# DLRM tower: pair dots moved to a three-term float32r split, eight one-hot features, and SBUF buffers shared or shrunk to make room

A Trainium2 kernel in raw Bass, reviewed for correctness before it was run.

## The reference

~~~python
import numpy as np
import jax
import jax.numpy as jnp
def _softmax(x, axis=-1):
    return jax.nn.softmax(x, axis=axis)
def _gelu(x):
    return jax.nn.gelu(x, approximate=True)
def _silu(x):
    return jax.nn.silu(x)
def _sigmoid(x):
    return jax.nn.sigmoid(x)
def _layernorm(x, axis=-1, eps=1e-05):
    m = jnp.mean(x, axis=axis, keepdims=True)
    v = jnp.var(x, axis=axis, keepdims=True)
    return (x - m) / jnp.sqrt(v + eps)
def _scatter_add(tgt, idx, src, axis=0):
    return tgt.at[idx].add(src)
def _segment_sum(src, seg, n):
    return jax.ops.segment_sum(src, seg, n)
kernel_name = 'mk_dlrm_tower_d1_rec_r8_786a94'
def setup_inputs(seed: int=0):
    np.random.seed(seed)
    _w = jnp.asarray
    def _rec_inputs():
        import jax
        import jax.numpy as jnp
        _tk = jax.random.key(seed)
        dense_ctx = jax.random.normal(jax.random.fold_in(_tk, 190), (2048, 16), jnp.float32)
        ids = jnp.stack([jax.random.randint(jax.random.fold_in(_tk, 200 + f), (2048,), 0, v, jnp.int32) for f, v in enumerate([12500, 12500, 125000, 12500, 1000, 1250, 1250, 12500, 1250, 12500, 1250, 1250, 12500, 1000, 1250, 12500, 1250, 12500, 1000, 1000, 1250, 1000, 1000, 1000, 1250, 1250, 1250])], axis=1)
        tbl_0 = 0.05 * jax.random.normal(jax.random.fold_in(_tk, 500 + 0), (12500, 128), jnp.float32)
        tbl_1 = 0.05 * jax.random.normal(jax.random.fold_in(_tk, 500 + 1), (12500, 128), jnp.float32)
        tbl_2 = 0.05 * jax.random.normal(jax.random.fold_in(_tk, 500 + 2), (125000, 128), jnp.float32)
        tbl_3 = 0.05 * jax.random.normal(jax.random.fold_in(_tk, 500 + 3), (12500, 128), jnp.float32)
        tbl_4 = 0.05 * jax.random.normal(jax.random.fold_in(_tk, 500 + 4), (1000, 128), jnp.float32)
        tbl_5 = 0.05 * jax.random.normal(jax.random.fold_in(_tk, 500 + 5), (1250, 128), jnp.float32)
        tbl_6 = 0.05 * jax.random.normal(jax.random.fold_in(_tk, 500 + 6), (1250, 128), jnp.float32)
        tbl_7 = 0.05 * jax.random.normal(jax.random.fold_in(_tk, 500 + 7), (12500, 128), jnp.float32)
        tbl_8 = 0.05 * jax.random.normal(jax.random.fold_in(_tk, 500 + 8), (1250, 128), jnp.float32)
        tbl_9 = 0.05 * jax.random.normal(jax.random.fold_in(_tk, 500 + 9), (12500, 128), jnp.float32)
        tbl_10 = 0.05 * jax.random.normal(jax.random.fold_in(_tk, 500 + 10), (1250, 128), jnp.float32)
        tbl_11 = 0.05 * jax.random.normal(jax.random.fold_in(_tk, 500 + 11), (1250, 128), jnp.float32)
        tbl_12 = 0.05 * jax.random.normal(jax.random.fold_in(_tk, 500 + 12), (12500, 128), jnp.float32)
        tbl_13 = 0.05 * jax.random.normal(jax.random.fold_in(_tk, 500 + 13), (1000, 128), jnp.float32)
        tbl_14 = 0.05 * jax.random.normal(jax.random.fold_in(_tk, 500 + 14), (1250, 128), jnp.float32)
        tbl_15 = 0.05 * jax.random.normal(jax.random.fold_in(_tk, 500 + 15), (12500, 128), jnp.float32)
        tbl_16 = 0.05 * jax.random.normal(jax.random.fold_in(_tk, 500 + 16), (1250, 128), jnp.float32)
        tbl_17 = 0.05 * jax.random.normal(jax.random.fold_in(_tk, 500 + 17), (12500, 128), jnp.float32)
        tbl_18 = 0.05 * jax.random.normal(jax.random.fold_in(_tk, 500 + 18), (1000, 128), jnp.float32)
        tbl_19 = 0.05 * jax.random.normal(jax.random.fold_in(_tk, 500 + 19), (1000, 128), jnp.float32)
        tbl_20 = 0.05 * jax.random.normal(jax.random.fold_in(_tk, 500 + 20), (1250, 128), jnp.float32)
        tbl_21 = 0.05 * jax.random.normal(jax.random.fold_in(_tk, 500 + 21), (1000, 128), jnp.float32)
        tbl_22 = 0.05 * jax.random.normal(jax.random.fold_in(_tk, 500 + 22), (1000, 128), jnp.float32)
        tbl_23 = 0.05 * jax.random.normal(jax.random.fold_in(_tk, 500 + 23), (1000, 128), jnp.float32)
        tbl_24 = 0.05 * jax.random.normal(jax.random.fold_in(_tk, 500 + 24), (1250, 128), jnp.float32)
        tbl_25 = 0.05 * jax.random.normal(jax.random.fold_in(_tk, 500 + 25), (1250, 128), jnp.float32)
        tbl_26 = 0.05 * jax.random.normal(jax.random.fold_in(_tk, 500 + 26), (1250, 128), jnp.float32)
        _rk = jax.random.fold_in(_tk, 7)
        W_top1 = 0.0521996 * jax.random.normal(jax.random.fold_in(_tk, 801), (367, 512), jnp.float32)
        W_top2 = 0.0441942 * jax.random.normal(jax.random.fold_in(_tk, 802), (512, 256), jnp.float32)
        W_top3 = 0.0625 * jax.random.normal(jax.random.fold_in(_tk, 803), (256, 1), jnp.float32)
        b_top1 = jnp.zeros((512,), jnp.float32)
        b_top2 = jnp.zeros((256,), jnp.float32)
        return (dense_ctx, ids, tbl_0, tbl_1, tbl_2, tbl_3, tbl_4, tbl_5, tbl_6, tbl_7, tbl_8, tbl_9, tbl_10, tbl_11, tbl_12, tbl_13, tbl_14, tbl_15, tbl_16, tbl_17, tbl_18, tbl_19, tbl_20, tbl_21, tbl_22, tbl_23, tbl_24, tbl_25, tbl_26, W_top1, b_top1, W_top2, b_top2, W_top3)
    dense_ctx, ids, tbl_0, tbl_1, tbl_2, tbl_3, tbl_4, tbl_5, tbl_6, tbl_7, tbl_8, tbl_9, tbl_10, tbl_11, tbl_12, tbl_13, tbl_14, tbl_15, tbl_16, tbl_17, tbl_18, tbl_19, tbl_20, tbl_21, tbl_22, tbl_23, tbl_24, tbl_25, tbl_26, W_top1, b_top1, W_top2, b_top2, W_top3 = _rec_inputs()
    def _L0_rec_setup():
        import jax, jax.numpy as jnp
        import numpy as np
        def _tri_indices(num_feas):
            return np.array([i * num_feas + j for j in range(1, num_feas) for i in range(j)], dtype=np.int32)
        key = jax.random.key(seed)
        batch, num_feas, embed_dim = (2048, 27, 128)
        inputs = jax.random.normal(key, (batch, num_feas, embed_dim), dtype=jnp.float32)
        return {'inputs': inputs, 'num_feas': num_feas}
    _L0_rec_all = _L0_rec_setup()
    _L0_rec_in = {k: v for k, v in _L0_rec_all.items() if k in ()}
    del _L0_rec_all
    return {'dense_ctx': dense_ctx, 'ids': ids, 'tbl_0': tbl_0, 'tbl_1': tbl_1, 'tbl_2': tbl_2, 'tbl_3': tbl_3, 'tbl_4': tbl_4, 'tbl_5': tbl_5, 'tbl_6': tbl_6, 'tbl_7': tbl_7, 'tbl_8': tbl_8, 'tbl_9': tbl_9, 'tbl_10': tbl_10, 'tbl_11': tbl_11, 'tbl_12': tbl_12, 'tbl_13': tbl_13, 'tbl_14': tbl_14, 'tbl_15': tbl_15, 'tbl_16': tbl_16, 'tbl_17': tbl_17, 'tbl_18': tbl_18, 'tbl_19': tbl_19, 'tbl_20': tbl_20, 'tbl_21': tbl_21, 'tbl_22': tbl_22, 'tbl_23': tbl_23, 'tbl_24': tbl_24, 'tbl_25': tbl_25, 'tbl_26': tbl_26, 'W_top1': W_top1, 'b_top1': b_top1, 'W_top2': W_top2, 'b_top2': b_top2, 'W_top3': W_top3}
def reference(dense_ctx, ids, tbl_0, tbl_1, tbl_2, tbl_3, tbl_4, tbl_5, tbl_6, tbl_7, tbl_8, tbl_9, tbl_10, tbl_11, tbl_12, tbl_13, tbl_14, tbl_15, tbl_16, tbl_17, tbl_18, tbl_19, tbl_20, tbl_21, tbl_22, tbl_23, tbl_24, tbl_25, tbl_26, W_top1, b_top1, W_top2, b_top2, W_top3):
    import jax
    import jax.numpy as jnp
    def _L0_rec_ref(inputs, num_feas):
        import jax, jax.numpy as jnp
        import numpy as np
        def _tri_indices(num_feas):
            return np.array([i * num_feas + j for j in range(1, num_feas) for i in range(j)], dtype=np.int32)
        dot = jnp.einsum('bnd,bmd->bnm', inputs, inputs)
        idx = jnp.asarray(_tri_indices(num_feas))
        flat = dot.reshape(inputs.shape[0], num_feas * num_feas)
        return flat[:, idx]
    e = jnp.stack([tbl_0[ids[:, 0]], tbl_1[ids[:, 1]], tbl_2[ids[:, 2]], tbl_3[ids[:, 3]], tbl_4[ids[:, 4]], tbl_5[ids[:, 5]], tbl_6[ids[:, 6]], tbl_7[ids[:, 7]], tbl_8[ids[:, 8]], tbl_9[ids[:, 9]], tbl_10[ids[:, 10]], tbl_11[ids[:, 11]], tbl_12[ids[:, 12]], tbl_13[ids[:, 13]], tbl_14[ids[:, 14]], tbl_15[ids[:, 15]], tbl_16[ids[:, 16]], tbl_17[ids[:, 17]], tbl_18[ids[:, 18]], tbl_19[ids[:, 19]], tbl_20[ids[:, 20]], tbl_21[ids[:, 21]], tbl_22[ids[:, 22]], tbl_23[ids[:, 23]], tbl_24[ids[:, 24]], tbl_25[ids[:, 25]], tbl_26[ids[:, 26]]], axis=1)
    z = _L0_rec_ref(e, 27)
    z = z.reshape(z.shape[0], -1)
    h = jnp.concatenate([z, dense_ctx], axis=1)
    h = jnp.maximum(h @ W_top1 + b_top1, 0.0)
    h = jnp.maximum(h @ W_top2 + b_top2, 0.0)
    y = h @ W_top3
    return y
_drawn_inputs = setup_inputs
def setup_inputs(seed=0):
    import zlib
    import numpy as np
    out = dict(_drawn_inputs(seed))
    spreads = {'b_top1': (0.0, 0.1), 'b_top2': (0.0, 0.1)}
    factors = {}
    for name, (base, spread) in spreads.items():
        noise = np.random.default_rng([zlib.crc32(name.encode()), seed]).standard_normal(out[name].shape)
        drawn = base * np.exp(spread * noise) if base else spread * noise
        out[name] = jnp.asarray(drawn.astype(out[name].dtype))
    for name, factor in factors.items():
        out[name] = (out[name] * factor).astype(out[name].dtype)
    return out
~~~

## The kernel before

This version passed the check below.

~~~python
from contextlib import ExitStack
import concourse.bass as bass
from concourse import mybir
P = 128
F32 = mybir.dt.float32
F32R = mybir.dt.float32r
I32 = mybir.dt.int32
ONE_HOT = (4, 13, 18, 19, 20, 21, 22, 23, 24)
ROWS_PER_CHUNK = 125
ALU = mybir.AluOpType
ACT = mybir.ActivationFunctionType
def dlrm_tower(nc, dense, ids, idsT, tables, w1, b1, w2, b2, w3, y):
    B, FEATS = ids.shape
    D = tables[0].shape[1]
    DENSE = dense.shape[1]
    H1, H2 = w2.shape
    FLAT = w1.shape[0]
    PAIRS = FEATS * (FEATS - 1) // 2
    assert D == P and FLAT == PAIRS + DENSE
    TILE = P
    TT = 4
    BLOCK = TILE * TT
    BLOCKS = B // BLOCK
    ROWS = 32
    J = P // ROWS
    G = BLOCK // J
    GT = TILE // J
    N = FEATS - 1
    PER_BANK = 4
    GATHERED = [f for f in range(FEATS) if f not in ONE_HOT]
    GF = len(GATHERED)
    QUADS = -(-GF // PER_BANK)
    HALF = BLOCK // 2
    HT = HALF // TILE
    O = len(ONE_HOT)
    R = ROWS_PER_CHUNK
    CHUNKS = [tables[f].shape[0] // R for f in ONE_HOT]
    MAXC = max(CHUNKS)
    GROUP = MAXC // 2
    SLOTS = 4
    GH = 2 * O
    O_FIRST = (O + 1) // 2
    STEPS = O + HT * QUADS
    STAGES = 4
    assert all(tables[f].shape[0] == R * c and c % 2 == 0 for f, c in zip(ONE_HOT, CHUNKS))
    assert 2 * GH % SLOTS == 0 and 2 * STEPS % 2 == 0
    UNIT = 2 * PER_BANK
    UNITS = GT // UNIT
    ZB = -(-N // PER_BANK)
    KC = -(-FLAT // P)
    C1 = H1 // P
    C2 = H2 // P
    def quad(q):
        return GATHERED[q * PER_BANK:(q + 1) * PER_BANK]
    assert all(quad(q)[-1] - quad(q)[0] == len(quad(q)) - 1 for q in range(QUADS))
    def group_chunks(o, i):
        return range(i * CHUNKS[o] // 2, (i + 1) * CHUNKS[o] // 2)
    def one_hot_step(o):
        return o if o < O_FIRST else o + QUADS
    def quad_step(t, q):
        return O_FIRST + q if t == 0 else O + QUADS + q
    ctx = ExitStack()
    with ctx:
        def sb(name, shape, dt=F32):
            return ctx.enter_context(nc.sbuf_tensor(name, shape, dt))
        def ps(name, shape):
            return ctx.enter_context(nc.psum_tensor(name, shape, F32))
        def sem(name):
            return ctx.enter_context(nc.semaphore(name))
        idx = sb("idx", [P, TT, FEATS], I32)
        emb = sb("emb", [P, 2, GF, D])
        tbl_parts = sb("tbl_parts", [R, 2, sum(CHUNKS), D], F32R)
        ids_rows = sb("ids_rows", [R, O, HALF], I32)
        one_hot = sb("one_hot", [R, SLOTS, GROUP, HALF], F32R)
        row_i = sb("row_i", [R, MAXC], I32)
        row_of = sb("row_of", [R, MAXC])
        embT = sb("embT", [P, 2, TILE, ROWS])
        gram = sb("gram", [P, N, G])
        flat = sb("flat", [P, J, FLAT])
        flatT = sb("flatT", [P, KC, BLOCK])
        h1T = sb("h1T", [P, C1, BLOCK])
        h2T = sb("h2T", [P, C2, BLOCK])
        y_sb = sb("y_sb", [1, BLOCK])
        w1_sb = sb("w1_sb", [P, KC, H1])
        w2_sb = sb("w2_sb", [P, C1, H2])
        w3_sb = sb("w3_sb", [P, C2])
        b1_sb = sb("b1_sb", [P, C1])
        b2_sb = sb("b2_sb", [P, C2])
        ident = sb("ident", [P, P])
        gram_flat = gram[0:R, :, :].rearrange("p n g -> p (n g)")
        stage = [gram_flat[:, 0:MAXC * D], gram_flat[:, MAXC * D:2 * MAXC * D],
                 h1T[0:R, :, :].rearrange("p c n -> p (c n)")[:, 0:MAXC * D],
                 flatT[0:R, :, :].rearrange("p c n -> p (c n)")[:, 0:MAXC * D]]
        part_at = [sum(CHUNKS[:o]) for o in range(O)]
        embT_ps = [ps(f"embT_ps{i}", [P, 512]) for i in range(2)]
        gram_ps = [ps(f"gram_ps{i}", [P, 2, 512]) for i in range(2)]
        late_ps = [ps(f"late_ps{i}", [P, 512]) for i in range(2)]
        ident_zeroed = sem("ident_zeroed")
        ident_ready = sem("ident_ready")
        pad_zeroed = sem("pad_zeroed")
        weights_loaded = sem("weights_loaded")
        idx_loaded = [sem(f"idx_loaded{t}") for t in range(TT)]
        gathered = [[sem(f"gathered{b}_{q}") for q in range(QUADS)] for b in range(2)]
        gather_allowed = sem("gather_allowed")
        turned = sem("turned")
        rows_numbered = sem("rows_numbered")
        row_of_ready = sem("row_of_ready")
        staged = [sem(f"staged{i}") for i in range(STAGES)]
        high_ready = sem("high_ready")
        low_ready = sem("low_ready")
        ids_loaded = [sem(f"ids_loaded{o}") for o in range(O)]
        one_hot_built = sem("one_hot_built")
        one_hot_used = sem("one_hot_used")
        embT_ready = sem("embT_ready")
        dotted = sem("dotted")
        gram_ready = sem("gram_ready")
        z_turned = sem("z_turned")
        flat_ready = sem("flat_ready")
        dense_loaded = sem("dense_loaded")
        flat_turned = sem("flat_turned")
        flatT_ready = sem("flatT_ready")
        h1_summed = sem("h1_summed")
        h1_ready = sem("h1_ready")
        h2_summed = sem("h2_summed")
        h2_ready = sem("h2_ready")
        y_summed = sem("y_summed")
        y_ready = sem("y_ready")
        y_stored = sem("y_stored")
        block = ctx.enter_context(nc.Block())
        def each_block(eng, body):
            body(0)
            with eng.Fori(1, BLOCKS) as s:
                body(s)
        def first(s):
            return isinstance(s, int) and s == 0
        @block.sync
        def _(sp):
            def load_idx(s, t):
                if not first(s):
                    sp.wait_ge(turned, QUADS * (TT * (s - 1) + t + 1))
                sp.dma_start(idx[:, t, :], ids[bass.ds(s * BLOCK + t * TILE, TILE), :]).then_inc(idx_loaded[t], 16)
            def load_ids(s, half):
                for o, f in enumerate(ONE_HOT):
                    if not (first(s) and half == 0):
                        sp.wait_ge(one_hot_built, GH * (2 * s + half - 1) + 2 * (o + 1))
                    src = idsT[f:f + 1, bass.ds(s * BLOCK + half * HALF, HALF)].to_broadcast([R, HALF])
                    sp.dma_start(ids_rows[:, o, :], src).then_inc(ids_loaded[o], 16)
            def load_dense(s):
                if not first(s):
                    sp.wait_ge(flat_turned, KC * s)
                src = dense[bass.ds(s * BLOCK, BLOCK), :].rearrange("(g j) f -> g j f", j=J)
                sp.dma_start(flat[:, :, PAIRS:FLAT], src).then_inc(dense_loaded, 16)
            load_idx(0, 0)
            load_ids(0, 0)
            for t in range(1, TT):
                load_idx(0, t)
            for k in range(KC):
                rows = min(P, FLAT - k * P)
                sp.dma_start(w1_sb[0:rows, k, :], w1[k * P:k * P + rows, :]).then_inc(weights_loaded, 16)
            sp.dma_start(w2_sb[:, :, :], w2.rearrange("(k p) n -> p k n", p=P)).then_inc(weights_loaded, 16)
            sp.dma_start(w3_sb[:, :], w3).then_inc(weights_loaded, 16)
            sp.dma_start(b1_sb[:, :], b1).then_inc(weights_loaded, 16)
            sp.dma_start(b2_sb[:, :], b2).then_inc(weights_loaded, 16)
            load_dense(0)
            load_ids(0, 1)
            with sp.Fori(1, BLOCKS) as s:
                for half in range(2):
                    for t in range(half * HT, (half + 1) * HT):
                        load_idx(s, t)
                    load_ids(s, half)
                load_dense(s)
        @block.gpsimd
        def _(pool):
            pool.memset(ident[:, :], 0.0).then_inc(ident_zeroed, 1)
            pool.wait_ge(ident_zeroed, 1)
            pool.affine_select(out=ident[:, :], in_=ident[:, :], compare_op=ALU.not_equal, fill=1.0, base=0,
                               pattern=[[-1, P]], channel_multiplier=1).then_inc(ident_ready, 1)
            pool.iota(row_i[:, :], pattern=[[R, MAXC]], base=0, channel_multiplier=1).then_inc(rows_numbered, 1)
            def gathers(s):
                for t in range(TT):
                    pool.wait_ge(idx_loaded[t], 16 * (s + 1))
                    for q in range(QUADS):
                        if not (first(s) and t < 2):
                            pool.wait_ge(turned, QUADS * (TT * s + t - 2) + q + 1)
                        pool.sem_inc(gather_allowed, 1)
                        for i, f in enumerate(quad(q)):
                            pool.indirect_dma_start(
                                emb[:, t % 2, q * PER_BANK + i, :], None, tables[f][:, :],
                                bass.IndirectOffsetOnAxis(ap=idx[:, t, f:f + 1], axis=0),
                            ).then_inc(gathered[t % 2][q], 16)
            each_block(pool, gathers)
        @block.tensor
        def _(pe):
            pe.wait_ge(ident_ready, 1)
            pe.wait_ge(pad_zeroed, 2)
            def bank_free(s, half, step):
                if not (first(s) and half == 0 and step < 2):
                    pe.wait_ge(embT_ready, STEPS * (2 * s + half) + step - 1)
            def read_one_hot(s, half, o):
                step = one_hot_step(o)
                bank_free(s, half, step)
                out = embT_ps[(half * STEPS + step) % 2][:, 0:HALF]
                if first(s) and half == 0:
                    pe.wait_ge(low_ready, o + 1)
                for i in range(2):
                    k = 2 * o + i
                    pe.wait_ge(one_hot_built, GH * (2 * s + half) + k + 1)
                    for c, chunk in enumerate(group_chunks(o, i)):
                        for part in range(2):
                            last = pe.matmul(out, tbl_parts[:, part, part_at[o] + chunk, :],
                                             one_hot[:, (half * GH + k) % SLOTS, c, :],
                                             start=(chunk == 0 and part == 0),
                                             stop=(chunk == CHUNKS[o] - 1 and part == 1))
                    last.then_inc(one_hot_used, 1)
            def turn(s, t):
                half = t // HT
                for q in range(QUADS):
                    step = quad_step(t % HT, q)
                    pe.wait_ge(gathered[t % 2][q], 16 * len(quad(q)) * (2 * s + t // 2 + 1))
                    bank_free(s, half, step)
                    for i in range(len(quad(q))):
                        last = pe.transpose(embT_ps[(half * STEPS + step) % 2][:, i * P:(i + 1) * P],
                                            emb[:, t % 2, q * PER_BANK + i, :], ident[:, :])
                    last.then_inc(turned, 1)
            def dots(s, t):
                for u in range(UNITS):
                    if not (first(s) and t == 0 and u < 2):
                        pe.wait_ge(gram_ready, UNITS * (TT * s + t) + u - 1)
                    for i in range(UNIT):
                        c = (u * UNIT + i) * J
                        o = gram_ps[u % 2][:, i // PER_BANK, (i % PER_BANK) * J * N:(i % PER_BANK + 1) * J * N]
                        last = pe.matmul(o, embT[:, t % 2, c:c + J, :], embT[:, t % 2, c:c + J, 1:FEATS],
                                         start=True, stop=True)
                    last.then_inc(dotted, 1)
            def turn_dots(s):
                pe.wait_ge(gram_ready, UNITS * TT * (s + 1))
                if not first(s):
                    pe.wait_ge(y_ready, s)
                for z in range(ZB):
                    if z >= 2:
                        pe.wait_ge(flat_ready, ZB * s + z - 1)
                    for i, n in enumerate(range(z * PER_BANK, min(N, (z + 1) * PER_BANK))):
                        last = pe.transpose(late_ps[z % 2][:, i * P:(i + 1) * P], gram[:, n, :], ident[:, :])
                    last.then_inc(z_turned, 1)
            def turn_flat(s):
                pe.wait_ge(flat_ready, ZB * (s + 1))
                pe.wait_ge(dense_loaded, 16 * (s + 1))
                for k in range(KC):
                    rows = min(P, FLAT - k * P)
                    if k >= 2:
                        pe.wait_ge(flatT_ready, KC * s + k - 1)
                    for j in range(J):
                        last = pe.transpose(late_ps[(ZB + k) % 2][0:rows, j * P:(j + 1) * P],
                                            flat[:, j, k * P:k * P + rows], ident[:, :])
                    last.then_inc(flat_turned, 1)
            def layer1(s):
                pe.wait_ge(flatT_ready, KC * (s + 1))
                for c in range(C1):
                    if c >= 2:
                        pe.wait_ge(h1_ready, C1 * s + c - 1)
                    for k in range(KC):
                        rows = min(P, FLAT - k * P)
                        last = pe.matmul(late_ps[(ZB + KC + c) % 2][:, :], w1_sb[0:rows, k, c * P:(c + 1) * P],
                                         flatT[0:rows, k, :], start=(k == 0), stop=(k == KC - 1))
                    last.then_inc(h1_summed, 1)
            def layer2(s):
                pe.wait_ge(h1_ready, C1 * (s + 1))
                for c in range(C2):
                    for k in range(C1):
                        last = pe.matmul(late_ps[(ZB + KC + C1 + c) % 2][:, :], w2_sb[:, k, c * P:(c + 1) * P],
                                         h1T[:, k, :], start=(k == 0), stop=(k == C1 - 1))
                    last.then_inc(h2_summed, 1)
            def layer3(s):
                pe.wait_ge(h2_ready, C2 * (s + 1))
                for k in range(C2):
                    last = pe.matmul(late_ps[(ZB + KC + C1 + C2) % 2][0:1, :], w3_sb[:, k:k + 1], h2T[:, k, :],
                                     start=(k == 0), stop=(k == C2 - 1))
                last.then_inc(y_summed, 1)
            def body(s):
                for half in range(2):
                    for o in range(O_FIRST):
                        read_one_hot(s, half, o)
                    if half == 0 and not first(s):
                        turn_dots(s - 1)
                    turn(s, half * HT)
                    for o in range(O_FIRST, O):
                        read_one_hot(s, half, o)
                    turn(s, half * HT + 1)
                    if not first(s):
                        if half == 0:
                            turn_flat(s - 1)
                        else:
                            layer2(s - 1)
                    pe.wait_ge(embT_ready, STEPS * (2 * s + half + 1))
                    dots(s, half * HT)
                    dots(s, half * HT + 1)
                    if not first(s):
                        if half == 0:
                            layer1(s - 1)
                        else:
                            layer3(s - 1)
                if first(s):
                    pe.wait_ge(weights_loaded, 16 * (KC + 4))
            each_block(pe, body)
            turn_dots(BLOCKS - 1)
            turn_flat(BLOCKS - 1)
            layer1(BLOCKS - 1)
            layer2(BLOCKS - 1)
            layer3(BLOCKS - 1)
        @block.vector
        def _(dve):
            for b in range(2):
                dve.memset(embT[:, b, :, FEATS:ROWS], 0.0).then_inc(pad_zeroed, 1)
            dve.wait_ge(rows_numbered, 1)
            dve.tensor_copy(row_of[:, :], row_i[:, :]).then_inc(row_of_ready, 1)
            dve.wait_ge(row_of_ready, 1)
            def split_low(o):
                at = slice(part_at[o], part_at[o] + CHUNKS[o])
                raw = stage[o % STAGES][:, 0:CHUNKS[o] * D].rearrange("p (c d) -> p c d", d=D)
                dve.wait_ge(high_ready, o + 1)
                dve.tensor_tensor(tbl_parts[:, 1, at, :], raw, tbl_parts[:, 0, at, :].bitcast(F32),
                                  ALU.subtract).then_inc(low_ready, 1)
            def build(s, half, o):
                dve.wait_ge(ids_loaded[o], 16 * (2 * s + half + 1))
                for i in range(2):
                    k = 2 * o + i
                    if not (first(s) and half == 0 and k < SLOTS):
                        dve.wait_ge(one_hot_used, GH * (2 * s + half) + k - SLOTS + 1)
                    for c, chunk in enumerate(group_chunks(o, i)):
                        last = dve.tensor_scalar(one_hot[:, (half * GH + k) % SLOTS, c, :], ids_rows[:, o, :],
                                                 row_of[:, chunk:chunk + 1], None, ALU.is_equal)
                    last.then_inc(one_hot_built, 1)
            def copy_dots(s):
                if not first(s):
                    dve.wait_ge(flat_turned, KC * s)
                for z in range(ZB):
                    dve.wait_ge(z_turned, ZB * s + z + 1)
                    for i, n in enumerate(range(z * PER_BANK + 1, min(N, (z + 1) * PER_BANK) + 1)):
                        at = n * (n - 1) // 2
                        last = dve.tensor_copy(
                            flat[:, :, at:at + n],
                            late_ps[z % 2][:, i * P:(i + 1) * P].rearrange("p (j m) -> p j m", j=J)[:, :, 0:n])
                    last.then_inc(flat_ready, 1)
            def body(s):
                for half in range(2):
                    for o in range(O):
                        if half == 0 and o == O_FIRST and not first(s):
                            copy_dots(s - 1)
                        if first(s) and half == 0:
                            split_low(o)
                        build(s, half, o)
            each_block(dve, body)
            copy_dots(BLOCKS - 1)
        @block.scalar
        def _(act):
            def load_table(o):
                f = ONE_HOT[o]
                act.dma_start(stage[o % STAGES][:, 0:CHUNKS[o] * D].rearrange("p (c d) -> p c d", d=D),
                              tables[f].rearrange("(c p) d -> p c d", p=R)).then_inc(staged[o % STAGES], 16)
            def split_high(o):
                raw = stage[o % STAGES][:, 0:CHUNKS[o] * D].rearrange("p (c d) -> p c d", d=D)
                act.wait_ge(staged[o % STAGES], 16 * (o // STAGES + 1))
                act.copy(tbl_parts[:, 0, part_at[o]:part_at[o] + CHUNKS[o], :], raw).then_inc(high_ready, 1)
            def copy_one_hot(s, half, o):
                step = one_hot_step(o)
                act.wait_ge(one_hot_used, GH * (2 * s + half) + 2 * (o + 1))
                act.copy(embT[:, :, :, ONE_HOT[o]],
                         embT_ps[(half * STEPS + step) % 2][:, 0:HALF].rearrange("p (t c) -> p t c", t=HT),
                         ).then_inc(embT_ready, 1)
            def copy_turned(s, t):
                half = t // HT
                for q in range(QUADS):
                    step = quad_step(t % HT, q)
                    n = len(quad(q))
                    act.wait_ge(turned, QUADS * (TT * s + t) + q + 1)
                    act.copy(
                        embT[:, t % 2, :, quad(q)[0]:quad(q)[0] + n].rearrange("p c f -> p f c"),
                        embT_ps[(half * STEPS + step) % 2][:, 0:n * P].rearrange("p (f c) -> p f c", f=n),
                    ).then_inc(embT_ready, 1)
            def copy_gram(s, t):
                if t == 0 and not first(s):
                    act.wait_ge(z_turned, ZB * s)
                for u in range(UNITS):
                    act.wait_ge(dotted, UNITS * (TT * s + t) + u + 1)
                    g = t * GT + u * UNIT
                    for j in range(J):
                        rows = slice(j * ROWS, (j + 1) * ROWS)
                        src = gram_ps[u % 2][rows, :, 0:PER_BANK * J * N].rearrange(
                            "p b (g j n) -> p b g j n", g=PER_BANK, j=J)[:, :, :, j, :]
                        dst = gram[rows, :, g:g + UNIT].rearrange("p n (b g) -> p b g n", b=2)
                        last = act.copy(dst, src)
                    last.then_inc(gram_ready, 1)
            def copy_flat(s):
                for k in range(KC):
                    rows = min(P, FLAT - k * P)
                    act.wait_ge(flat_turned, KC * s + k + 1)
                    act.copy(flatT[0:rows, k, :], late_ps[(ZB + k) % 2][0:rows, :]).then_inc(flatT_ready, 1)
            def relu1(s):
                for c in range(C1):
                    act.wait_ge(h1_summed, C1 * s + c + 1)
                    act.activation(h1T[:, c, :], late_ps[(ZB + KC + c) % 2][:, :], ACT.Relu,
                                   bias=b1_sb[:, c:c + 1]).then_inc(h1_ready, 1)
            def relu2(s):
                for c in range(C2):
                    act.wait_ge(h2_summed, C2 * s + c + 1)
                    act.activation(h2T[:, c, :], late_ps[(ZB + KC + C1 + c) % 2][:, :], ACT.Relu,
                                   bias=b2_sb[:, c:c + 1]).then_inc(h2_ready, 1)
            def store(s):
                act.wait_ge(y_summed, s + 1)
                if not first(s):
                    act.wait_ge(y_stored, 16 * s)
                act.copy(y_sb[0:1, :].rearrange("a (g j) -> a j g", j=J),
                         late_ps[(ZB + KC + C1 + C2) % 2][0:1, :].rearrange("a (j g) -> a j g", j=J),
                         ).then_inc(y_ready, 1)
                act.wait_ge(y_ready, s + 1)
                act.dma_start(y[bass.ds(s * BLOCK, BLOCK), :].rearrange("n a -> a n"),
                              y_sb[0:1, :]).then_inc(y_stored, 16)
            def body(s):
                for half in range(2):
                    if not (first(s) and half == 0):
                        act.wait_ge(dotted, UNITS * HT * (2 * s + half))
                    for o in range(O_FIRST):
                        copy_one_hot(s, half, o)
                    copy_turned(s, half * HT)
                    for o in range(O_FIRST, O):
                        copy_one_hot(s, half, o)
                    copy_turned(s, half * HT + 1)
                    if not first(s):
                        if half == 0:
                            copy_flat(s - 1)
                        else:
                            relu2(s - 1)
                    if first(s) and half == 0:
                        act.wait_ge(low_ready, O)
                    copy_gram(s, half * HT)
                    copy_gram(s, half * HT + 1)
                    if not first(s):
                        if half == 0:
                            relu1(s - 1)
                        else:
                            store(s - 1)
                if first(s):
                    act.wait_ge(weights_loaded, 16 * (KC + 4))
            for o in range(STAGES):
                load_table(o)
            for o in range(O):
                split_high(o)
                if o >= 1 and o - 1 + STAGES < O:
                    act.wait_ge(low_ready, o)
                    load_table(o - 1 + STAGES)
            each_block(act, body)
            copy_flat(BLOCKS - 1)
            relu1(BLOCKS - 1)
            relu2(BLOCKS - 1)
            store(BLOCKS - 1)
            act.wait_ge(y_stored, 16 * BLOCKS)
def kernel(**inputs):
    import numpy as np
    import concourse.bacc as bacc
    from concourse.bass_utils import run_bass_kernel_spmd
    arrays = {name: np.ascontiguousarray(a) for name, a in inputs.items()}
    for name in ("b_top1", "b_top2", "W_top3"):
        arrays[name] = np.ascontiguousarray(arrays[name].reshape(-1, P).T)
    arrays["idsT"] = np.ascontiguousarray(arrays["ids"].T)
    nc = bacc.Bacc("TRN2", target_bir_lowering=False, num_devices=1)
    ap = {name: nc.dram_tensor(f"in_{name}", a.shape, mybir.dt.from_np(a.dtype), kind="ExternalInput").ap()
          for name, a in arrays.items()}
    feats = arrays["ids"].shape[1]
    y = nc.dram_tensor("out_y", (arrays["ids"].shape[0], 1), F32, kind="ExternalOutput").ap()
    dlrm_tower(nc, ap["dense_ctx"], ap["ids"], ap["idsT"], [ap[f"tbl_{f}"] for f in range(feats)], ap["W_top1"], ap["b_top1"],
               ap["W_top2"], ap["b_top2"], ap["W_top3"], y)
    r = run_bass_kernel_spmd(nc, [{f"in_{name}": a for name, a in arrays.items()}], core_ids=[0])
    return r.results[0]["out_y"]
~~~

## The change

The change replaces the fp32 pair-dot matmuls with three float32r matmuls over a high part and a low part of the transposed embeddings, so `embT` gains a part dimension. The one-hot lookup writes its high and low sums to the two halves of one PSUM bank, and the vector engine derives the low part of the gathered features by subtraction. Room for the doubled `embT` comes from a four-slot `ids_rows` ring, two-chunk one-hot groups in six slots, one one-hot feature fewer, `flat` placed in `h1T`, and `h2T` placed in `flatT`. Table splitting is also interleaved with the first half-block, so lookups can start earlier.

~~~diff
--- before.py
+++ after.py
@@ -4,9 +4,9 @@
 P = 128
 F32 = mybir.dt.float32
 F32R = mybir.dt.float32r
 I32 = mybir.dt.int32
-ONE_HOT = (4, 13, 18, 19, 20, 21, 22, 23, 24)
+ONE_HOT = (4, 13, 18, 19, 20, 21, 22, 23)
 ROWS_PER_CHUNK = 125
 ALU = mybir.AluOpType
 ACT = mybir.ActivationFunctionType
 def dlrm_tower(nc, dense, ids, idsT, tables, w1, b1, w2, b2, w3, y):
@@ -35,16 +35,20 @@
     O = len(ONE_HOT)
     R = ROWS_PER_CHUNK
     CHUNKS = [tables[f].shape[0] // R for f in ONE_HOT]
     MAXC = max(CHUNKS)
-    GROUP = MAXC // 2
-    SLOTS = 4
-    GH = 2 * O
-    O_FIRST = (O + 1) // 2
+    GROUP = 2
+    GROUPS = [c // GROUP for c in CHUNKS]
+    GROUP_AT = [sum(GROUPS[:o]) for o in range(O + 1)]
+    GH = GROUP_AT[O]
+    SLOTS = 6
+    ID_SLOTS = O // 2
+    O_FIRST = O // 2
+    O_AHEAD = 1
     STEPS = O + HT * QUADS
     STAGES = 4
-    assert all(tables[f].shape[0] == R * c and c % 2 == 0 for f, c in zip(ONE_HOT, CHUNKS))
-    assert 2 * GH % SLOTS == 0 and 2 * STEPS % 2 == 0
+    assert all(tables[f].shape[0] == R * c and c % GROUP == 0 for f, c in zip(ONE_HOT, CHUNKS))
+    assert 2 * GH % SLOTS == 0 and max(GROUPS) * O_AHEAD <= SLOTS
     UNIT = 2 * PER_BANK
     UNITS = GT // UNIT
     ZB = -(-N // PER_BANK)
     KC = -(-FLAT // P)
@@ -52,10 +56,8 @@
     C2 = H2 // P
     def quad(q):
         return GATHERED[q * PER_BANK:(q + 1) * PER_BANK]
     assert all(quad(q)[-1] - quad(q)[0] == len(quad(q)) - 1 for q in range(QUADS))
-    def group_chunks(o, i):
-        return range(i * CHUNKS[o] // 2, (i + 1) * CHUNKS[o] // 2)
     def one_hot_step(o):
         return o if o < O_FIRST else o + QUADS
     def quad_step(t, q):
         return O_FIRST + q if t == 0 else O + QUADS + q
@@ -69,25 +71,26 @@
             return ctx.enter_context(nc.semaphore(name))
         idx = sb("idx", [P, TT, FEATS], I32)
         emb = sb("emb", [P, 2, GF, D])
         tbl_parts = sb("tbl_parts", [R, 2, sum(CHUNKS), D], F32R)
-        ids_rows = sb("ids_rows", [R, O, HALF], I32)
+        ids_rows = sb("ids_rows", [R, ID_SLOTS, HALF], I32)
         one_hot = sb("one_hot", [R, SLOTS, GROUP, HALF], F32R)
         row_i = sb("row_i", [R, MAXC], I32)
         row_of = sb("row_of", [R, MAXC])
-        embT = sb("embT", [P, 2, TILE, ROWS])
+        embT = sb("embT", [P, 2, 2, TILE, ROWS], F32R)
         gram = sb("gram", [P, N, G])
-        flat = sb("flat", [P, J, FLAT])
         flatT = sb("flatT", [P, KC, BLOCK])
         h1T = sb("h1T", [P, C1, BLOCK])
-        h2T = sb("h2T", [P, C2, BLOCK])
         y_sb = sb("y_sb", [1, BLOCK])
         w1_sb = sb("w1_sb", [P, KC, H1])
         w2_sb = sb("w2_sb", [P, C1, H2])
         w3_sb = sb("w3_sb", [P, C2])
         b1_sb = sb("b1_sb", [P, C1])
         b2_sb = sb("b2_sb", [P, C2])
         ident = sb("ident", [P, P])
+        flat = h1T[:, :, :].rearrange("p c n -> p (c n)")[:, 0:J * FLAT].rearrange("p (j k) -> p j k", j=J)
+        h2T = flatT
+        embT_feats = embT[:, :, :, :, :].rearrange("p t k c f -> p t k f c")
         gram_flat = gram[0:R, :, :].rearrange("p n g -> p (n g)")
         stage = [gram_flat[:, 0:MAXC * D], gram_flat[:, MAXC * D:2 * MAXC * D],
                  h1T[0:R, :, :].rearrange("p c n -> p (c n)")[:, 0:MAXC * D],
                  flatT[0:R, :, :].rearrange("p c n -> p (c n)")[:, 0:MAXC * D]]
@@ -107,12 +110,13 @@
         row_of_ready = sem("row_of_ready")
         staged = [sem(f"staged{i}") for i in range(STAGES)]
         high_ready = sem("high_ready")
         low_ready = sem("low_ready")
-        ids_loaded = [sem(f"ids_loaded{o}") for o in range(O)]
+        ids_loaded = [sem(f"ids_loaded{i}") for i in range(ID_SLOTS)]
         one_hot_built = sem("one_hot_built")
         one_hot_used = sem("one_hot_used")
         embT_ready = sem("embT_ready")
+        embT_low_ready = sem("embT_low_ready")
         dotted = sem("dotted")
         gram_ready = sem("gram_ready")
         z_turned = sem("z_turned")
         flat_ready = sem("flat_ready")
@@ -140,15 +144,16 @@
                     sp.wait_ge(turned, QUADS * (TT * (s - 1) + t + 1))
                 sp.dma_start(idx[:, t, :], ids[bass.ds(s * BLOCK + t * TILE, TILE), :]).then_inc(idx_loaded[t], 16)
             def load_ids(s, half):
                 for o, f in enumerate(ONE_HOT):
-                    if not (first(s) and half == 0):
-                        sp.wait_ge(one_hot_built, GH * (2 * s + half - 1) + 2 * (o + 1))
+                    if not (first(s) and half == 0 and o < ID_SLOTS):
+                        sp.wait_ge(one_hot_built, GH * (2 * s + half - (o < ID_SLOTS)) +
+                                   GROUP_AT[(o - ID_SLOTS) % O + 1])
                     src = idsT[f:f + 1, bass.ds(s * BLOCK + half * HALF, HALF)].to_broadcast([R, HALF])
-                    sp.dma_start(ids_rows[:, o, :], src).then_inc(ids_loaded[o], 16)
+                    sp.dma_start(ids_rows[:, o % ID_SLOTS, :], src).then_inc(ids_loaded[o % ID_SLOTS], 16)
             def load_dense(s):
                 if not first(s):
-                    sp.wait_ge(flat_turned, KC * s)
+                    sp.wait_ge(h2_summed, C2 * s)
                 src = dense[bass.ds(s * BLOCK, BLOCK), :].rearrange("(g j) f -> g j f", j=J)
                 sp.dma_start(flat[:, :, PAIRS:FLAT], src).then_inc(dense_loaded, 16)
             load_idx(0, 0)
             load_ids(0, 0)
@@ -192,25 +197,33 @@
         @block.tensor
         def _(pe):
             pe.wait_ge(ident_ready, 1)
             pe.wait_ge(pad_zeroed, 2)
+            turned_steps = [quad_step(t, q) for t in range(HT) for q in range(QUADS)]
             def bank_free(s, half, step):
-                if not (first(s) and half == 0 and step < 2):
-                    pe.wait_ge(embT_ready, STEPS * (2 * s + half) + step - 1)
+                if first(s) and half == 0 and step < 2:
+                    return
+                before = (step - 2) % STEPS
+                behind = 2 * s + half - (step < 2)
+                if before in turned_steps:
+                    pe.wait_ge(embT_low_ready, HT * QUADS * behind + turned_steps.index(before) + 1)
+                else:
+                    pe.wait_ge(embT_ready, STEPS * behind + before + 1)
             def read_one_hot(s, half, o):
                 step = one_hot_step(o)
                 bank_free(s, half, step)
-                out = embT_ps[(half * STEPS + step) % 2][:, 0:HALF]
                 if first(s) and half == 0:
                     pe.wait_ge(low_ready, o + 1)
-                for i in range(2):
-                    k = 2 * o + i
+                for i in range(GROUPS[o]):
+                    k = GROUP_AT[o] + i
                     pe.wait_ge(one_hot_built, GH * (2 * s + half) + k + 1)
-                    for c, chunk in enumerate(group_chunks(o, i)):
+                    for c in range(GROUP):
+                        chunk = i * GROUP + c
                         for part in range(2):
-                            last = pe.matmul(out, tbl_parts[:, part, part_at[o] + chunk, :],
+                            last = pe.matmul(embT_ps[(half * STEPS + step) % 2][:, part * HALF:(part + 1) * HALF],
+                                             tbl_parts[:, part, part_at[o] + chunk, :],
                                              one_hot[:, (half * GH + k) % SLOTS, c, :],
-                                             start=(chunk == 0 and part == 0),
+                                             start=(chunk == 0 and part == 0), skip_group_check=True,
                                              stop=(chunk == CHUNKS[o] - 1 and part == 1))
                     last.then_inc(one_hot_used, 1)
             def turn(s, t):
                 half = t // HT
@@ -227,11 +240,14 @@
                     if not (first(s) and t == 0 and u < 2):
                         pe.wait_ge(gram_ready, UNITS * (TT * s + t) + u - 1)
                     for i in range(UNIT):
                         c = (u * UNIT + i) * J
+                        high, low = (embT[:, t % 2, part, c:c + J, :] for part in range(2))
+                        high_right, low_right = high[:, :, 1:FEATS], low[:, :, 1:FEATS]
                         o = gram_ps[u % 2][:, i // PER_BANK, (i % PER_BANK) * J * N:(i % PER_BANK + 1) * J * N]
-                        last = pe.matmul(o, embT[:, t % 2, c:c + J, :], embT[:, t % 2, c:c + J, 1:FEATS],
-                                         start=True, stop=True)
+                        pe.matmul(o, high, high_right, start=True, stop=False)
+                        pe.matmul(o, high, low_right, start=False, stop=False)
+                        last = pe.matmul(o, low, high_right, start=False, stop=True)
                     last.then_inc(dotted, 1)
             def turn_dots(s):
                 pe.wait_ge(gram_ready, UNITS * TT * (s + 1))
                 if not first(s):
@@ -291,8 +307,9 @@
                             turn_flat(s - 1)
                         else:
                             layer2(s - 1)
                     pe.wait_ge(embT_ready, STEPS * (2 * s + half + 1))
+                    pe.wait_ge(embT_low_ready, HT * QUADS * (2 * s + half + 1))
                     dots(s, half * HT)
                     dots(s, half * HT + 1)
                     if not first(s):
                         if half == 0:
@@ -309,9 +326,9 @@
             layer3(BLOCKS - 1)
         @block.vector
         def _(dve):
             for b in range(2):
-                dve.memset(embT[:, b, :, FEATS:ROWS], 0.0).then_inc(pad_zeroed, 1)
+                dve.memset(embT[:, b, :, :, FEATS:ROWS], 0.0).then_inc(pad_zeroed, 1)
             dve.wait_ge(rows_numbered, 1)
             dve.tensor_copy(row_of[:, :], row_i[:, :]).then_inc(row_of_ready, 1)
             dve.wait_ge(row_of_ready, 1)
             def split_low(o):
@@ -320,20 +337,32 @@
                 dve.wait_ge(high_ready, o + 1)
                 dve.tensor_tensor(tbl_parts[:, 1, at, :], raw, tbl_parts[:, 0, at, :].bitcast(F32),
                                   ALU.subtract).then_inc(low_ready, 1)
             def build(s, half, o):
-                dve.wait_ge(ids_loaded[o], 16 * (2 * s + half + 1))
-                for i in range(2):
-                    k = 2 * o + i
+                dve.wait_ge(ids_loaded[o % ID_SLOTS], 16 * (2 * (2 * s + half) + o // ID_SLOTS + 1))
+                for i in range(GROUPS[o]):
+                    k = GROUP_AT[o] + i
                     if not (first(s) and half == 0 and k < SLOTS):
                         dve.wait_ge(one_hot_used, GH * (2 * s + half) + k - SLOTS + 1)
-                    for c, chunk in enumerate(group_chunks(o, i)):
+                    for c in range(GROUP):
+                        chunk = i * GROUP + c
                         last = dve.tensor_scalar(one_hot[:, (half * GH + k) % SLOTS, c, :], ids_rows[:, o, :],
                                                  row_of[:, chunk:chunk + 1], None, ALU.is_equal)
                     last.then_inc(one_hot_built, 1)
+            def turned_low(s, t):
+                half = t // HT
+                for q in range(QUADS):
+                    step = quad_step(t % HT, q)
+                    n = len(quad(q))
+                    f = slice(quad(q)[0], quad(q)[0] + n)
+                    dve.wait_ge(embT_ready, STEPS * (2 * s + half) + step + 1)
+                    dve.tensor_tensor(
+                        embT_feats[:, t % 2, 1, f, :],
+                        embT_ps[(half * STEPS + step) % 2][:, 0:n * P].rearrange("p (f c) -> p f c", f=n),
+                        embT_feats[:, t % 2, 0, f, :].bitcast(F32), ALU.subtract).then_inc(embT_low_ready, 1)
             def copy_dots(s):
                 if not first(s):
-                    dve.wait_ge(flat_turned, KC * s)
+                    dve.wait_ge(h2_summed, C2 * s)
                 for z in range(ZB):
                     dve.wait_ge(z_turned, ZB * s + z + 1)
                     for i, n in enumerate(range(z * PER_BANK + 1, min(N, (z + 1) * PER_BANK) + 1)):
                         at = n * (n - 1) // 2
@@ -343,17 +372,21 @@
                     last.then_inc(flat_ready, 1)
             def body(s):
                 for half in range(2):
                     for o in range(O):
-                        if half == 0 and o == O_FIRST and not first(s):
-                            copy_dots(s - 1)
                         if first(s) and half == 0:
                             split_low(o)
                         build(s, half, o)
+                        if o == O_FIRST - 1 + O_AHEAD:
+                            if half == 0 and not first(s):
+                                copy_dots(s - 1)
+                            turned_low(s, half * HT)
+                    turned_low(s, half * HT + 1)
             each_block(dve, body)
             copy_dots(BLOCKS - 1)
         @block.scalar
         def _(act):
+            SPLIT_AHEAD = 2
             def load_table(o):
                 f = ONE_HOT[o]
                 act.dma_start(stage[o % STAGES][:, 0:CHUNKS[o] * D].rearrange("p (c d) -> p c d", d=D),
                               tables[f].rearrange("(c p) d -> p c d", p=R)).then_inc(staged[o % STAGES], 16)
@@ -362,22 +395,21 @@
                 act.wait_ge(staged[o % STAGES], 16 * (o // STAGES + 1))
                 act.copy(tbl_parts[:, 0, part_at[o]:part_at[o] + CHUNKS[o], :], raw).then_inc(high_ready, 1)
             def copy_one_hot(s, half, o):
                 step = one_hot_step(o)
-                act.wait_ge(one_hot_used, GH * (2 * s + half) + 2 * (o + 1))
-                act.copy(embT[:, :, :, ONE_HOT[o]],
-                         embT_ps[(half * STEPS + step) % 2][:, 0:HALF].rearrange("p (t c) -> p t c", t=HT),
+                act.wait_ge(one_hot_used, GH * (2 * s + half) + GROUP_AT[o + 1])
+                act.copy(embT_feats[:, :, :, ONE_HOT[o], :],
+                         embT_ps[(half * STEPS + step) % 2][:, :].rearrange("p (k t c) -> p t k c", k=2, t=HT),
                          ).then_inc(embT_ready, 1)
             def copy_turned(s, t):
                 half = t // HT
                 for q in range(QUADS):
                     step = quad_step(t % HT, q)
                     n = len(quad(q))
                     act.wait_ge(turned, QUADS * (TT * s + t) + q + 1)
-                    act.copy(
-                        embT[:, t % 2, :, quad(q)[0]:quad(q)[0] + n].rearrange("p c f -> p f c"),
-                        embT_ps[(half * STEPS + step) % 2][:, 0:n * P].rearrange("p (f c) -> p f c", f=n),
-                    ).then_inc(embT_ready, 1)
+                    act.copy(embT_feats[:, t % 2, 0, quad(q)[0]:quad(q)[0] + n, :],
+                             embT_ps[(half * STEPS + step) % 2][:, 0:n * P].rearrange("p (f c) -> p f c", f=n),
+                             ).then_inc(embT_ready, 1)
             def copy_gram(s, t):
                 if t == 0 and not first(s):
                     act.wait_ge(z_turned, ZB * s)
                 for u in range(UNITS):
@@ -418,13 +450,17 @@
             def body(s):
                 for half in range(2):
                     if not (first(s) and half == 0):
                         act.wait_ge(dotted, UNITS * HT * (2 * s + half))
-                    for o in range(O_FIRST):
+                    for o in range(O):
+                        if first(s) and half == 0:
+                            if o + SPLIT_AHEAD < O:
+                                split_high(o + SPLIT_AHEAD)
                         copy_one_hot(s, half, o)
-                    copy_turned(s, half * HT)
-                    for o in range(O_FIRST, O):
-                        copy_one_hot(s, half, o)
+                        if first(s) and half == 0 and o + STAGES < O:
+                            load_table(o + STAGES)
+                        if o == O_FIRST - 1:
+                            copy_turned(s, half * HT)
                     copy_turned(s, half * HT + 1)
                     if not first(s):
                         if half == 0:
                             copy_flat(s - 1)
@@ -442,13 +478,10 @@
                 if first(s):
                     act.wait_ge(weights_loaded, 16 * (KC + 4))
             for o in range(STAGES):
                 load_table(o)
-            for o in range(O):
+            for o in range(SPLIT_AHEAD):
                 split_high(o)
-                if o >= 1 and o - 1 + STAGES < O:
-                    act.wait_ge(low_ready, o)
-                    load_table(o - 1 + STAGES)
             each_block(act, body)
             copy_flat(BLOCKS - 1)
             relu1(BLOCKS - 1)
             relu2(BLOCKS - 1)
~~~

## The check

The check is the build for the chip, then a run in the instruction-level simulator with its race detector on. The run must end, and the outputs must be finite and agree with the reference within bounds. The ways it can end:

A. it passes
B. a data race: two accesses to the same memory (SBUF, PSUM or DRAM) that nothing orders, a PSUM bank conflict among them
C. a semaphore race: a wait that different increments can meet, or an increment or clear that is not ordered with a wait and can change what the wait sees
D. deadlock or hang: instructions wait on each other for ever, whether the build finds the cycle, the simulator stops, or the run times out
E. NaN or inf turns up in an output or on the way
F. wrong values: finite, but they differ from the reference by more than the check allows
G. a read of memory that was never written or still holds another tile's data, or an access out of bounds
H. the build refuses the kernel: no space, an operand or instruction that the hardware rules do not allow, or a check of the builder such as low-precision accumulation
I. the chip stops the program with an error

## The review, before the run

**Constants.** `CHUNKS` is 8,8,8,8,10,8,8,8, `GROUPS` is 4,4,4,4,5,4,4,4, and `GH` is 33. `2 * GH % SLOTS` is 66 % 6 = 0. There are 19 gathered features in five contiguous quads, and `STEPS` is 18. The SBUF tensors sum to about 209,950 bytes per partition, against roughly 212,992 usable. It fits, narrowly.

**`ids_rows` ring (least trust).** The tensor is now `[R, ID_SLOTS, HALF]` with `ID_SLOTS = O // 2 = 4`. The loader writes `ids_rows[:, o % ID_SLOTS, :]`. The wait in `build` uses `ids_loaded[o % ID_SLOTS]`, and its count `2 * (2 * s + half) + o // ID_SLOTS + 1` is right for two fills per half.

The compare itself still reads `ids_rows[:, o, :]`, with `o` running from 0 to 7. For `o = 4` it selects index 4 of a dimension of size 4. On the last partition the flat offset is 124·1024 + 1024 = 128,000, the size of the whole tensor, so even a check of the whole pattern would catch it. No line brings the index back into range. If nothing checked it, the Trainium skill's SBUF page says such a pattern runs on along the same partition into whatever follows. That is probably `one_hot`, which the vector engine is itself writing.

**`flat` inside `h1T`.** `stage[2]` is `h1T[0:R]`, columns 0:1280, and holds tables 2 and 6. `load_dense(0)` has no wait of its own and writes columns 351:367 and 718:734, among others. SP has by then waited for `one_hot_built` ≥ 16 in `load_ids(0, 0)`, so `split_low(2)` is behind it.

`load_table(6)` is issued on ACT after `copy_one_hot(0, 0, 2)` and fills columns 0:1024 on 125 partitions. Nothing orders the two DMAs, or the dense DMA against `split_high(6)` and `split_low(6)`. This is a second, independent fault, a data race. It needs the kernel to build and run first.

In later blocks the sharing is ordered. `copy_dots` and `load_dense` wait on `h2_summed`, after layer 2 has read `h1T`. `relu1` follows `flatT_ready` through layer 1.

**`h2T = flatT`.** `relu2` waits on `h2_summed`, which follows layer 1's reads on PE. The next `copy_flat` waits on `flat_turned`, which comes after layer 3 in PE order. Safe.

**PSUM one-hot bank.** Only the first matmul has `start=True`. It clears the bank's written bits, so the first low matmul in columns 256:512 overwrites and the rest accumulate. The PSUM page of the Trainium skill allows this for disjoint columns. Safe.

**`embT_ps` banks.** `bank_free` waits on `embT_low_ready` when the step two back was a turned quad, and on `embT_ready` otherwise. The DVE subtraction starts after ACT's copy (`STEPS * (2 * s + half) + step + 1`), so the two readers do not collide. Safe.

**Progress.** `build` of feature 4 needs `one_hot_used` up to 15, and PE has given 16 after feature 3. So `turned_low` is reachable before PE must reuse those banks. `split_high(4)` waits for a second `staged[0]` fill, which `load_table(4)` issues after `copy_one_hot` of feature 0. SP's id waits start at `one_hot_built` ≥ 4. No cycle found.

**`embT` reuse.** ACT waits on `dotted` before a new half, and DVE writes low parts only after `embT_ready`. PE waits for both semaphores before `dots`. Safe.

**Numerics.** Dropping low·low leaves a very small error. A `memset` into a float32r tensor and float32r operands starting at feature 1 carry a slight build risk.

The unchanged index is met while the vector program is being built, before any simulated race can be seen. The cause is an access past the end of `ids_rows`, even if the builder is what reports it.

A 0.01, B 0.20, C 0.01, D 0.01, E 0.01, F 0.02, G 0.56, H 0.17, I 0.01

Forecast: G

## The result

The version was refused by the build.

~~~text
AssertionError: memset: ap has dtype dt.float32r, which MEMSET cannot write (the compiler back end fails NEFF generation with NCC_IXCG864, an ISA check); memset a float32 bitcast of the access pattern instead, ap.bitcast(dt.float32), which fills it with the constant's float32 bits (a float32r matmul truncates the low 12 mantissa bits of whatever the tile holds)
  line 503, in kernel: dlrm_tower(nc, ap["dense_ctx"], ap["ids"], ap["idsT"], [ap[f"tbl_{f}"] for f in range(feats)], ap["W_top1"], ap["b_top1"],
  line 327, in dlrm_tower: @block.vector
  line 330, in _: dve.memset(embT[:, b, :, :, FEATS:ROWS], 0.0).then_inc(pad_zeroed, 1)
~~~

## The repair

A later version passed the same check. Against the failing version:

~~~diff
--- before.py
+++ after.py
@@ -166,8 +166,9 @@
             sp.dma_start(w3_sb[:, :], w3).then_inc(weights_loaded, 16)
             sp.dma_start(b1_sb[:, :], b1).then_inc(weights_loaded, 16)
             sp.dma_start(b2_sb[:, :], b2).then_inc(weights_loaded, 16)
+            load_ids(0, 1)
+            sp.wait_ge(low_ready, O)
             load_dense(0)
-            load_ids(0, 1)
             with sp.Fori(1, BLOCKS) as s:
                 for half in range(2):
                     for t in range(half * HT, (half + 1) * HT):
@@ -327,7 +328,7 @@
         @block.vector
         def _(dve):
             for b in range(2):
-                dve.memset(embT[:, b, :, :, FEATS:ROWS], 0.0).then_inc(pad_zeroed, 1)
+                dve.memset(embT[:, b, :, :, FEATS:ROWS].bitcast(F32), 0.0).then_inc(pad_zeroed, 1)
             dve.wait_ge(rows_numbered, 1)
             dve.tensor_copy(row_of[:, :], row_i[:, :]).then_inc(row_of_ready, 1)
             dve.wait_ge(row_of_ready, 1)
@@ -345,7 +346,7 @@
                         dve.wait_ge(one_hot_used, GH * (2 * s + half) + k - SLOTS + 1)
                     for c in range(GROUP):
                         chunk = i * GROUP + c
-                        last = dve.tensor_scalar(one_hot[:, (half * GH + k) % SLOTS, c, :], ids_rows[:, o, :],
+                        last = dve.tensor_scalar(one_hot[:, (half * GH + k) % SLOTS, c, :], ids_rows[:, o % ID_SLOTS, :],
                                                  row_of[:, chunk:chunk + 1], None, ALU.is_equal)
                     last.then_inc(one_hot_built, 1)
             def turned_low(s, t):
~~~

## Which parts matter

Each of these was run through the same check:

- only the part of the repair at lines 169 to 170 (from `load_dense(0)`) of the failing version: was refused by the build, as before
- only the part of the repair at lines 330 to 330 (from `dve.memset(embT[:, b, :, :, FEATS:ROWS], 0.0).then_inc(pad_zeroed, 1)`) of the failing version: was refused by the build ("IndexError: index 4 for dimension 1 is out of range [0, 4) for [125, 4, 256]. Note bass does not support negative indexing. /   line 384, in _: each_block(dve, body) /   line 135, in each_block: body(0)")
- only the part of the repair at lines 348 to 348 (from `last = dve.tensor_scalar(one_hot[:, (half * GH + k) % SLOTS, c, :], id`) of the failing version: was refused by the build, as before
- the repair without its part at lines 169 to 170 (from `load_dense(0)`) of the failing version: failed with a data race ("RaceCondition: Single-core race (core 0) / WRITE(h1T) without proper synchronization with prior op WRITE(h1T) that updates staged2 to 32, but this WRITE only waited on staged2 >= 16. Both are SDMA packets (numbered per (queue, engine) ring, over the whole run, in the order their producers registered them): prior is packets on HWDGE queue of Activation (qActDynamicHW) engines 0,1,2,3,4 (#6 on engine 0); current is packets on HWDGE queue of SP (qSPDynamicHW) engines 0,1,2,3,4,5,6,7,8,9,10,11,12,13,14,15 (#19 on engine 0): different DMA queues, and nothing ")
- the repair without its part at lines 330 to 330 (from `dve.memset(embT[:, b, :, :, FEATS:ROWS], 0.0).then_inc(pad_zeroed, 1)`) of the failing version: was refused by the build, as before
- the repair without its part at lines 348 to 348 (from `last = dve.tensor_scalar(one_hot[:, (half * GH + k) % SLOTS, c, :], id`) of the failing version: was refused by the build ("IndexError: index 4 for dimension 1 is out of range [0, 4) for [125, 4, 256]. Note bass does not support negative indexing. /   line 385, in _: each_block(dve, body) /   line 135, in each_block: body(0)")

## Why

**The first failure.** The change gives `embT` a new dtype: `embT = sb("embT", [P, 2, 2, TILE, ROWS], F32R)`. The pad fill was adapted to the extra dimension only: `dve.memset(embT[:, b, :, :, FEATS:ROWS], 0.0).then_inc(pad_zeroed, 1)`. Its access pattern is now float32r. The builder refuses it: "ap has dtype dt.float32r, which MEMSET cannot write".

In the passing version `embT` was F32, so the same fill was legal. The float32r tensors of that version, `tbl_parts` and `one_hot`, were written by copies, subtractions and compares, never by a memset.

**Why it comes first.** The memset is the first instruction of the vector function. `each_block(dve, body)`, through which every `build` is emitted, stands further down. The tool stops at line 330, so neither of the two faults below could be reported.

**The second fault.** `ids_rows` has `ID_SLOTS` = 4 slots, and the loader writes slot `o % ID_SLOTS`, but `build` reads `ids_rows[:, o, :]`. At o = 4 the index leaves the dimension. With only the memset repaired, the build stops there: "index 4 for dimension 1 is out of range [0, 4) for [125, 4, 256]".

**The third fault.** `flat` and `stage[2]` now share `h1T`. Table 6 goes to stage 6 % 4 = 2, and it is the second load on that stage, so it raises `staged[2]` to 32. In the failing version SP issues `load_dense(0)` after `load_ids(0, 0)`. The last wait in there is `one_hot_built` ≥ `GROUP_AT[4]` = 16, which feature 3 meets. That proves that table 2 was staged and split, but says nothing of table 6.

The race message agrees: the prior write "updates staged2 to 32", but the later one "only waited on staged2 >= 16". That pair fits `load_table(6)` and `load_dense(0)`; the message names queues and `h1T`, not the source lines.

**The repair.** `.bitcast(F32)` on the memset's pattern removes the reported refusal. It is a cure: it fills the same bytes with the float32 bits of 0.0, and the truncation of low mantissa bits that the message mentions leaves zero unchanged. Without this part, the build refuses as before; with it alone, that message is gone and the index error appears.

`ids_rows[:, o % ID_SLOTS, :]` removes the index error and reads the slot the loader filled. `sp.wait_ge(low_ready, O)` makes SP wait until all eight tables are split, which orders the dense load after table 6 has been staged and read.

The parts at 169 to 170 and at 348 have nothing to do with the reported message: alone, each leaves the refusal as it was. But the kernel does not pass without them.

**Not settled.** The part at 169 to 170 was run as one piece. Moved ahead of `load_dense(0)`, `load_ids(0, 1)` itself ends on a wait for `one_hot_built` ≥ 33 + 16 = 49. Vector program order puts that after `split_low(7)`. Whether the move alone, or the `low_ready` wait alone, would satisfy the race detector was not run.

## On a chip

The refused memset cannot reach a chip: the tool message says the compiler back end would fail NEFF generation on this memset with NCC_IXCG864, an ISA check. This rests on that message; nothing shown tells what the silicon would do with such an instruction.

## The review in hindsight

The review saw the right line and passed over it: "A `memset` into a float32r tensor and float32r operands starting at feature 1 carry a slight build risk." It called the risk slight without giving a reason. The code gave a reason for doubt. The diff changes `embT` to F32R and keeps the memset, while the passing version holds no memset into an F32R tensor.

The order was misjudged as well. "The unchanged index is met while the vector program is being built, before any simulated race can be seen" holds for the index against the race, but the two memsets stand above `each_block(dve, body)` in the same function. They therefore had to be closed before the index could be called first.

The out-of-range `ids_rows[:, o, :]` at o = 4 and the race between the table 6 load and the dense load were both real. Runs of parts of the repair show each of them, and the reasoning given for them holds. They come second and third, though, so the forecast of G missed H, which had been given 0.17.

## What to carry to other kernels

When a tile's dtype changes to float32r, go through every instruction that writes the tile and ask whether it may write that dtype: the builder refuses a memset there and accepts one through a float32 bitcast of the access pattern. By the tool message, a float32r matmul truncates the low 12 mantissa bits of what such a fill leaves, so check that the constant survives this, as 0.0 does. When a buffer becomes a ring, reduce the index modulo the slots at every reader as well as at the loader. When two uses come to share a tensor, order the first write of one after the last load and the last read of the other's data, counting each reload of a stage. Several faults can stand in one change, and a build that stops at one refused instruction reports neither the refusals further on nor any race.
